# A change to a kernel

A Trainium2 kernel in raw Bass. Each change is traced through the code before it is run; then its result is given, and at the end why.

## The inputs

The reference program's inputs, by name, type and shape:

~~~text
x: float32 [8, 100, 512]
ctx_2048: float32 [8, 361, 512]
g_xattn: float32 [1]
g_ffn: float32 [1]
L0_xattn_Wq: float32 [512, 512]
L0_xattn_bq: float32 [512]
L0_xattn_Wkv: float32 [512, 1024]
L0_xattn_bkv: float32 [1024]
L0_xattn_Wp: float32 [512, 512]
L0_xattn_bp: float32 [512]
L0_ffn_Wg: float32 [16, 512]
L0_ffn_W1: float32 [16, 352, 512]
L0_ffn_W3: float32 [16, 352, 512]
L0_ffn_W2: float32 [16, 512, 352]
L0_ffn_Ws1: float32 [704, 512]
L0_ffn_Ws3: float32 [704, 512]
L0_ffn_Ws2: float32 [512, 704]
~~~

## The kernel

This version passes the check below. Parts that the changes do not touch are left out, as marked.

~~~python
import math
from contextlib import ExitStack
import concourse.bass as bass
from concourse import mybir
def gated_xattn_moe_kernel(
    nc: bass.Bass,
    x: bass.AP,
    ctx_t: bass.AP,
    g_xattn: bass.AP,
    g_ffn: bass.AP,
    wq: bass.AP,
    bq: bass.AP,
    wkv: bass.AP,
    bkv: bass.AP,
    wp: bass.AP,
    bp: bass.AP,
    wg_t: bass.AP,
    w_up: bass.AP,
    w_down: bass.AP,
    out: bass.AP,
):
    f32, bf16, i16 = mybir.dt.float32, mybir.dt.bfloat16, mybir.dt.int16
    u8, u16 = mybir.dt.uint8, mybir.dt.uint16
    ALU, ACT, AX = mybir.AluOpType, mybir.ActivationFunctionType, mybir.AxisListType
    P = 128
    NTOK, D = x.shape
    DC = D // P
    NKEY = ctx_t.shape[2]
    H, HD = 16, 32
    HG = P // HD
    NG = H // HG
    T = (NTOK + P - 1) // P
    TAIL = NTOK - (T - 1) * P
    KT = (NKEY + P - 1) // P
    KPAD = KT * P
    PAIRS = NKEY // 2
    PC = (PAIRS + P - 1) // P
    PPAD = PC * P
    VPAD = 2 * PPAD
    E = wg_t.shape[2]
    EX = w_up.shape[0]
    INTER = w_up.shape[2] // (2 * DC)
    IC = w_down.shape[2] // D
    IW = [min(P, INTER - P * c) for c in range(IC)]
    EG, TOPG, TOPK = 4, 2, 4
    SHARED = EX - E
    MAXT = (NTOK * TOPK - E) // P + E + 1
    MINT = NTOK * TOPK // P
    SU = SHARED * T
    PRE = 9
    POST = SU - PRE
    def shared_step(u):
        if u < PRE - T:
            return 0, u
        return (1, u - (PRE - T)) if u < PRE else (0, u - T)
    ADDED = [0, 4, 10, 16, 4 * T]
    POS_STEP = 3
    POS, TOT = 0, T * E
    LN_EPS = 1e-5
    QSCALE = 1.0 / math.sqrt(HD)
    LOG255 = math.log(255.0)
    BANK = 512
    NB = 3
    BLOCK_W = [PAIRS // NB + (1 if i < PAIRS % NB else 0) for i in range(NB)]
    BLOCK_A = [sum(BLOCK_W[:i]) for i in range(NB)]
    MAX_SPANS, MAX_BANK = [[(0, 0), (1, 0)], [(0, 1)], [(0, 2), (1, 1)], [(1, 2)]], [0, 2]
    EXP_SPANS, EXP_BANK = [[(0, i), (1, i)] for i in range(NB)], [3, 5]
    NM, NE, OUT_BANK = len(MAX_SPANS), len(EXP_SPANS), 7
    ctx = ExitStack()
    with ctx:
        def sb(name, shape, dt):
            return ctx.enter_context(nc.sbuf_tensor(name, shape, dt))
        def sem(name):
            return ctx.enter_context(nc.semaphore(name))
        key_parts = nc.dram_tensor("key_parts", [KPAD, H * P], bf16, kind="Internal").ap()
        expert_in = nc.dram_tensor("expert_in", [(MAXT + 1) * P, D], f32, kind="Internal").ap()
        expert_out = nc.dram_tensor("expert_out", [(MAXT + 1) * P, D], f32, kind="Internal").ap()
        ZEROED = [(expert_in, a) for a in range(MAXT + 1)]
        ZEROED += [(expert_out, a) for a in range(MINT, MAXT + 1)]
        arena_a = sb("arena_a", [P, DC * KPAD + 3 * DC * D], f32)
        arena_b = sb("arena_b", [P, 4608], f32)
        x_sb = sb("x_sb", [P, T, D], f32)
        bias_rows = sb("bias_rows", [P, 3, D], f32)
        bv_col = sb("bv_col", [P, NG], f32)
        xt = sb("xt", [P, T * D], f32)
        q_t = sb("q_t", [P, H, T * P], bf16)
        v_q = sb("v_q", [P, 2 * PC, D], bf16)
# ... lines 88 to 92 left out
        ident = sb("ident", [P, P], f32)
# ... lines 94 to 145 left out
        before = sb("before", [P, E, E], f32)
        before_g = sb("before_g", [P, EG, EG], f32)
        ps = ctx.enter_context(nc.psum_tensor("ps", [P, 8, BANK], f32))
# ... lines 149 to 151 left out
        def bf_view(a, cols):
            return arena_a[:, a:a + cols // 2].bitcast(bf16)
# ... lines 154 to 157 left out
        NK = len(k_t)
# ... lines 159 to 161 left out
        def p_room(words):
            at[0] += words
            return arena_a[:, at[0] - words:at[0]]
        p_u8 = [p_room(PPAD // 2).bitcast(u8) for _ in range(NP8)]
        pt_u8 = [p_room(PPAD // 2).bitcast(u8) for _ in range(NT8)]
        p_t = [p_room(PPAD).bitcast(bf16).rearrange("p (c q) -> p c q", q=P) for _ in range(NPT)]
        UPC, DNC = 2 * DC * INTER, IC * D
        SLOT = UPC + DNC
        RING = 3
        def slot_for(n):
            return 0 if n == 0 else 1 + (n - 1) % RING
        x_rows = xt[:, 0:2 * D].rearrange("p (b d) -> p b d", b=2)
        xe_t = xt[:, 2 * D:4 * D].rearrange("p (b k q) -> p b k q", b=2, k=DC)
        y_rows = xt[:, 4 * D:6 * D].rearrange("p (b d) -> p b d", b=2)
        xn = arena_b[:, 0:T * D].rearrange("p (t d) -> p t d", t=T)
        v_f = arena_b[:, 0:KPAD]
        v_i = arena_b[:, KPAD:KPAD + PPAD].bitcast(i16).rearrange("p (j i) -> p j i", j=2)
        v_b = arena_b[:, KPAD:KPAD + PPAD].bitcast(bf16)
        v_fs = [v_f, xt[:, 0:KPAD]]
        x_t = xt[:, :].rearrange("p (k q) -> p k q", k=DC)
        attn = xt[:, :].rearrange("p (t d) -> p t d", t=T)
        zero_tile = xt[:, KPAD:KPAD + D]
        q_f32 = q_t[:, :, :].rearrange("p h q -> p (h q)").bitcast(f32)
        attn_t = q_f32[:, 0:DC * T * P].rearrange("p (k q) -> p k q", k=DC)
        x2_t = q_f32[:, DC * T * P:2 * DC * T * P].rearrange("p (k q) -> p k q", k=DC)
        y_sb = v_q[:, :, :].rearrange("p c d -> p (c d)").bitcast(f32)[:, 0:T * D].rearrange("p (t d) -> p t d", t=T)
        wp_sb = w_qkv[:, 0, :, :]
        h_act = proj_f
        h_mul = proj_d
        h_t = proj_r
# ... lines 192 to 199 left out
        NGATHER = 8
# ... lines 201 to 203 left out
        CTX_PIECE = 6 * P
# ... lines 205 to 209 left out
        s_xn = sem("normed_ready")
# ... lines 211 to 261 left out
        s_rows = sem("token_rows_ready")
        s_slots = sem("slots_ready")
        s_zero = sem("zeros_ready")
        s_ztile = sem("zero_tile_ready")
        s_xz = sem("expert_in_zeroed")
        s_scat = [sem(f"tokens_scattered_{j}") for j in range(TOPK)]
        s_win = [sem(f"weights_in_{i}") for i in range(RING + 1)]
        s_wready = sem("expert_weights_ready")
        s_xr = [sem("expert_rows_in_0"), sem("expert_rows_in_1")]
        s_xtr = sem("expert_rows_transposes_done")
        s_xec = sem("expert_rows_transposed_copied")
        s_h = sem("up_products_done")
        s_silu = sem("silu_done")
        s_hm = sem("hidden_ready")
        s_htr = sem("hidden_transposes_done")
        s_ht = sem("hidden_transposed_copied")
        s_y = sem("down_product_done")
        s_ya = sem("down_product_read")
        s_ys = [sem("expert_rows_out_0"), sem("expert_rows_out_1")]
# ... lines 281 to 288 left out
        s_sp = sem("sp_waits_passed")
        def rows_in(s, q):
            return 16 * (s // 2 + 1) if isinstance(s, int) else (s - q) * 8 + 16
        NV = (NKEY + BANK - 1) // BANK
        LEAD = 3
        FIRST = 2
        NP = T + KT
        def spread(a, shape):
            return a.unsqueeze(2).to_broadcast(shape)
        GT = HG * (T - 1) + 1
        NTILE = NG * GT
        LAST = (NG - 1) * GT
        HEADWISE = (HG - 2) * (T - 1)
        LAST_PLACES = [(NG - 1, (NG - 1) * HG + i // (T - 1), i % (T - 1)) for i in range(HEADWISE)]
# ... lines 303 to 306 left out
        def tile_place(n):
            if n >= LAST:
                return LAST_PLACES[n - LAST]
            g, r = divmod(n, GT)
            return (g, None, T - 1) if r == GT - 1 else (g, g * HG + r // (T - 1), r % (T - 1))
        COMPLETE = [LAST + LAST_PLACES.index((NG - 1, H - 1, t)) for t in range(T - 1)]
        LAST_TAIL = LAST + LAST_PLACES.index((NG - 1, None, T - 1))
        INV_LAG = 3
        INV_ORDER = sorted([(n, t) for t, n in enumerate(COMPLETE)] + [(LAST_TAIL, None)], key=lambda a: a[0])
        block = ctx.enter_context(nc.Block())
        @block.sync
        def _(sp):
            for t in range(T):
                rows = P if t < T - 1 else TAIL
                if t == T - 1:
                    sp.wait_ge(s_pad, 1)
                sp.dma_start(x_sb[0:rows, t, :], x[t * P:t * P + rows, :]).then_inc(s_x[t], 16)
                if t == FIRST - 1:
                    sp.dma_start(w_qkv[:, 0, :, :], wq.rearrange("(k p) n -> p k n", p=P)).then_inc(s_wq, 16)
# ... lines 326 to 347 left out
            KQ = 4
            KROWS = KPAD // KQ
            def load_key_rows(head, r):
                sp.dma_start_transpose(k_t[head % NK][:, r * KROWS:(r + 1) * KROWS].unsqueeze(1),
                                       key_parts[r * KROWS:(r + 1) * KROWS, head * P:(head + 1) * P]
                                       ).then_inc(s_kt[head % NK], 16)
            def load_keys(head):
                for r in range(KQ):
                    load_key_rows(head, r)
            def transpose_values(g):
                sp.wait_ge(s_vb, g + 1)
                sp.dma_start_transpose(v_q[:, :, g * P:(g + 1) * P], v_b).then_inc(s_vq, 16)
            GROUP_AT = {NV * (g + 1) + LEAD: g for g in range(NG)}
            for kt in range(KT):
                sp.wait_ge(s_parts, kt + 1)
                if kt < 2:
                    sp.wait_ge(s_fourth, kt + 1)
                sp.dma_start(key_parts[kt * P:(kt + 1) * P, :],
                             parts[:, (T + kt) % 2].rearrange("p h g d -> p (h g d)")).then_inc(s_kp[(T + kt) % 2], 16)
                if kt == 0:
                    sp.wait_ge(s_ztile, 1)
                for rows, a in ZEROED[len(ZEROED) * kt // KT:len(ZEROED) * (kt + 1) // KT]:
                    sp.dma_start(rows[a * P:(a + 1) * P, :], zero_tile).then_inc(s_xz, 16)
                if kt in GROUP_AT and kt < KT - 1:
                    transpose_values(GROUP_AT[kt])
            sp.wait_ge(s_kp[T % 2], 16 * ((KT + 1) // 2))
            sp.wait_ge(s_kp[(T + 1) % 2], 16 * (KT // 2))
            sp.wait_ge(s_proj, NP)
            load_keys(0)
            for g in range(NG - 1):
                if NV * (g + 1) + LEAD >= KT - 1:
                    transpose_values(g)
# ... lines 380 to 382 left out
            def transpose_p(n):
                sp.wait_ge(s_exp, NE * (n + 1))
                if n >= NT8:
                    sp.wait_ge(s_conv, n - NT8 + 1)
                sp.dma_start_transpose(pt_u8[n % NT8].bitcast(u16).rearrange("p (c q) -> p c q", q=P),
                                       p_u8[n % NP8].bitcast(u16)).then_inc(s_pt[n % NT8], 16)
            for n in range(NTILE):
                g, head, t = tile_place(n)
# ... lines 391 to 404 left out
            def load_weights(n):
                slot = slot_for(n)
                sp.dma_start(arena_a[:, slot * SLOT:slot * SLOT + UPC], w_up[n]).then_inc(s_win[slot], 16)
                sp.dma_start(arena_a[:, slot * SLOT + UPC:(slot + 1) * SLOT], w_down[n]).then_inc(s_win[slot], 16)
            def weights_ready(n):
                sp.wait_ge(s_win[slot_for(n)], 32 * (1 if n == 0 else (n - 1) // RING + 1))
                sp.sem_inc(s_wready, 1)
# ... lines 412 to 419 left out
            for n in range(4, EX):
# ... lines 421 to 424 left out
                else:
                    if leaves == SHARED:
                        sp.wait_ge(s_slots, 1)
                    e = leaves - SHARED
                    sp.wait_ge(s_y, sp.value_load(end_step[0:1, e:e + 1], min_val=1, max_val=PRE + MAXT))
                    sp.sem_inc(s_sp, 1)
                load_weights(n)
            weights_ready(EX - 2)
            weights_ready(EX - 1)
            for t in range(T):
                rows = P if t < T - 1 else TAIL
                sp.wait_ge(s_store, t + 1)
                sp.dma_start(out[t * P:t * P + rows, :], y_sb[0:rows, t, :]).then_inc(s_done, 16)
            sp.wait_ge(s_done, 16 * T)
        @block.tensor
        def _(pe):
            mm = nc.tensor.matmul
            def transpose_tile(src, t, done, copied, base, bank=0):
                if t >= 2:
                    pe.wait_ge(copied, base + t - 1)
                for k in range(DC):
                    last = nc.tensor.transpose(ps[:, bank + t % 2, k * P:(k + 1) * P],
                                               src[:, t, k * P:(k + 1) * P], ident[:, :])
                last.then_inc(done, 1)
            def project(j):
                if j == 0:
# ... lines 451 to 459 left out
                for k in range(DC):
                    src = x_t[:, k, j * P:(j + 1) * P] if j < T else ctx_sb[:, k, (j - T) * P:(j - T + 1) * P]
                    last = mm(ps[:, 2 + j % 2, :], src, w_qkv[:, 0 if j < T else 1, k, :],
                              start=(k == 0), stop=(k == DC - 1))
                last.then_inc(s_proj, 1)
            pe.wait_ge(s_ident, 1)
            for t in range(T):
                pe.wait_ge(s_xn, t + 1)
                transpose_tile(xn, t, s_tr, s_xt, 0)
                if t in (1, 2):
# ... lines 470 to 472 left out
            def make_values(v):
# ... lines 474 to 481 left out
                for k in range(DC):
                    last = mm(ps[:, 4 + v % 2, 0:w], w_qkv[:, 2, k, g * P:(g + 1) * P],
                              ctx_sb[:, k, c * BANK:c * BANK + w], start=(k == 0), stop=(k == DC - 1))
                last.then_inc(s_vps, 1)
            for kt in range(KT):
                project(T + kt)
# ... lines 488 to 505 left out
            def for_max(n, j):
                if not 0 <= n < NTILE:
                    return
                g, head, t = tile_place(n)
                if t == 0 and j == 0:
                    pe.wait_ge(s_kt[head % NK], 16 * 4 * (head // NK + 1))
                c = NM * n + j
                if c >= 2:
                    pe.wait_ge(s_max, c - 1)
                products(n, MAX_SPANS[j], MAX_BANK[c % 2]).then_inc(s_qa, 1)
            def for_exp(n, j):
                if not 0 <= n < NTILE:
                    return
                c = NE * n + j
                if c >= 2:
                    pe.wait_ge(s_exp, c - 1)
                products(n, EXP_SPANS[j], EXP_BANK[c % 2]).then_inc(s_qb, 1)
            def weigh_values(n):
                if not 0 <= n < NTILE:
                    return
                g, head, t = tile_place(n)
                a, w = (g * P, P) if head is None else (head * HD, HD)
                pe.wait_ge(s_conv, n + 1)
                if n:
                    pe.wait_ge(s_ao, n)
                for c in range(2 * PC):
                    last = mm(ps[:, OUT_BANK, 0:w], p_t[n % NPT][:, c, :], v_q[:, c, a:a + w],
                              start=(c == 0), stop=(c == 2 * PC - 1))
                last.then_inc(s_av, 1)
            pe.wait_ge(s_qt[0], 16 * ((T + 1) // 2))
            pe.wait_ge(s_qt[1], 16 * (T // 2))
# ... lines 537 to 556 left out
            def turn_attention(t):
                if t < T - 1:
                    pe.wait_ge(s_attn, t + 1)
                else:
                    pe.wait_ge(s_tout, 16 * HG)
                transpose_tile(attn, t, s_otr, s_ot, 0)
            def project_out(t):
                pe.wait_ge(s_ot, t + 1)
                if t >= 2:
                    pe.wait_ge(s_x1, t - 1)
                for k in range(DC):
                    last = mm(ps[:, 2 + t % 2, :], attn_t[:, k, t * P:(t + 1) * P], wp_sb[:, k, :],
                              start=(k == 0), stop=(k == DC - 1))
                last.then_inc(s_out, 1)
            def turn_normed(t):
                pe.wait_ge(s_xn, T + t + 1)
                transpose_tile(xn, t, s_tr, s_xt, T, 5)
            def route(r):
                pe.wait_ge(s_xt, T + r + 1)
                for k in range(DC):
                    last = mm(ps[:, 4, r * E:(r + 1) * E], x2_t[:, k, r * P:(r + 1) * P], wg_sb[:, k, :],
                              start=(k == 0), stop=(k == DC - 1))
                return last
# ... lines 580 to 610 left out
            def positions():
                pe.wait_ge(s_sel, 1)
                flat = lambda a: a.rearrange("p t e -> p (t e)")
                mm(ps[:, 0, POS:POS + T * E], upper[:, :], flat(sel[:, :, :]), start=True, stop=False)
                mm(ps[:, 0, POS:POS + T * E], ones[:, :], flat(sel_before[:, :, :]), start=False, stop=True)
                mm(ps[:, 0, TOT:TOT + E], ones[:, :], sel_total[:, :], start=True, stop=True).then_inc(s_pos, 1)
            def up(src, col, q, w):
                for k in range(DC):
                    last = mm(ps[:, 1 + 2 * q + w, 0:INTER], src(k),
                              arena_a[:, bass.ds(col + (w * DC + k) * INTER, INTER)],
                              start=(k == 0), stop=(k == DC - 1))
                return last
            def transpose_hidden(u, q):
                pe.wait_ge(s_hm, u + 1)
                if not isinstance(u, int) or u >= 1:
                    pe.wait_ge(s_ht, u)
                for c in range(IC):
                    last = nc.tensor.transpose(ps[0:IW[c], 5, c * P:(c + 1) * P],
                                               h_mul[:, q, c * P:c * P + IW[c]], ident[:, :])
                last.then_inc(s_htr, 1)
            def down(u, col, q):
                pe.wait_ge(s_ht, u + 1)
                if not isinstance(u, int) or u >= 2:
                    pe.wait_ge(s_ya, u - 1)
                for c in range(IC):
                    last = mm(ps[:, 6 + q, :], h_t[0:IW[c], q, c * P:(c + 1) * P],
                              arena_a[0:IW[c], bass.ds(col + UPC + c * D, D)], start=(c == 0), stop=(c == IC - 1))
                last.then_inc(s_y, 1)
            def transpose_rows(s, q):
                pe.wait_ge(s_xr[q], rows_in(s, q))
                if not isinstance(s, int) or s >= 1:
                    pe.wait_ge(s_xec, s)
                for k in range(DC):
                    last = nc.tensor.transpose(ps[:, 0, k * P:(k + 1) * P], x_rows[:, q, k * P:(k + 1) * P],
                                               ident[:, :])
                last.then_inc(s_xtr, 1)
            def shared(u, number, t, column_of, column_before):
                q = u % 2
                src = lambda k: x2_t[:, k, t * P:(t + 1) * P]
                if u >= 2:
                    pe.wait_ge(s_hm, number - 1)
                up(src, column_of, q, 0)
                if u:
                    transpose_hidden(number - 1, 1 - q)
                up(src, column_of, q, 1).then_inc(s_h, 1)
                if u:
                    down(number - 1, column_before, 1 - q)
            for u in range(PRE):
                part, t = shared_step(u)
                if u == POS_STEP:
                    positions()
                if u in (0, PRE - T):
                    pe.wait_ge(s_wready, part + 1)
                shared(u, u, t, part * SLOT, shared_step(max(u - 1, 0))[0] * SLOT)
            transpose_rows(0, 0)
            def column(s):
                return pe.value_load(weight_col[0:1, bass.ds(s, 1)], min_val=SLOT, max_val=RING * SLOT)
            def needed(s):
                return pe.value_load(weight_need[0:1, bass.ds(s, 1)], min_val=1, max_val=EX)
            def routed(s, q, col, need, col_before, look_up):
                u = PRE + s
                src = lambda k: xe_t[:, q, k, :]
                pe.wait_ge(s_wready, need)
                pe.wait_ge(s_xec, s + 1)
                pe.wait_ge(s_hm, u - 1)
                b = (PRE + q) % 2
                up(src, col, b, 0)
                found = look_up()
                transpose_hidden(u - 1, 1 - b)
                up(src, col, b, 1).then_inc(s_h, 1)
                transpose_rows(s + 1, 1 - q)
                down(u - 1, col_before, 1 - b)
                return found
            def pair(b, first):
                s0, s1 = b * 2, b * 2 + 1
                before = shared_step(PRE - 1)[0] * SLOT if first else column(s0 - 1)
                c0, need0 = column(s0), needed(s0)
                c1, need1 = routed(s0, 0, c0, need0, before, lambda: (column(s1), needed(s1)))
                routed(s1, 1, c1, need1, c0, lambda: None)
            pe.wait_ge(s_slots, 1)
            pairs = pe.value_load(n_pairs[0:1, 0:1], min_val=(MINT + 1) // 2, max_val=MAXT // 2)
            pair(0, True)
            with pe.Fori(1, pairs) as b:
# ... lines 694 to 700 left out
        def _(act):
            chain = [0]
            def link(ins):
                chain[0] += 1
                ins.then_inc(s_act, 1)
                act.wait_ge(s_act, chain[0])
            def copy_transposed(t, done, count, copied, dst, bank=0):
                act.wait_ge(done, count + t + 1)
                src = ps[:, bank + t % 2, :].rearrange("p (k q) -> p k q", k=DC)
                nc.scalar.copy(dst[:, :, t * P:(t + 1) * P], src).then_inc(copied, 1)
            def root(n, t):
                act.wait_ge(s_var, (n - 1) * T + t + 1)
                nc.scalar.activation(std[:, t:t + 1], std[:, t:t + 1], ACT.Sqrt).then_inc(s_std, 1)
            def spread_query(j):
                act.wait_ge(s_qint, j + 1)
                if j >= 2:
                    act.wait_ge(s_qt[j % 2], 16 * (j // 2))
                nc.scalar.copy(parts[:, j % 2].rearrange("p h g d -> p g h d"),
                               proj_i[:, j % 2, :].rearrange("p (h d) -> p h d", h=H).unsqueeze(1)
                               .to_broadcast([P, HG, H, HD])).then_inc(s_qi, 1)
# ... lines 721 to 733 left out
            def copy_values(v):
                g, c = divmod(v, NV)
                w = min(BANK, NKEY - c * BANK)
                act.wait_ge(s_vps, v + 1)
                if c == 0 and g >= 2:
                    act.wait_ge(s_vi, g - 1)
                nc.scalar.activation(v_fs[g % 2][:, c * BANK:c * BANK + w], ps[:, 4 + v % 2, 0:w], ACT.Identity,
                                     bias=bv_col[:, g:g + 1]).then_inc(s_vf, 1)
            act.wait_ge(s_small, 16 * 7)
            for kt in range(KT):
                j = T + kt
                act.wait_ge(s_kd, kt + 1)
                if kt < 2:
                    act.wait_ge(s_qt[j % 2], 16 * ((T + 1 - j % 2) // 2))
                else:
                    act.wait_ge(s_kp[j % 2], 16 * (kt // 2))
                nc.scalar.copy(parts[:, j % 2, :, 0, :], proj_d[:, j % 2, :].rearrange("p (h d) -> p h d", h=H)
                               ).then_inc(s_hi, 1)
                if kt > LEAD:
                    copy_values(kt - LEAD - 1)
                act.wait_ge(s_rest, kt + 1)
                nc.scalar.copy(parts[:, j % 2, :, 1, :], proj_r[:, j % 2, :].rearrange("p (h d) -> p h d", h=H)
                               ).then_inc(s_mid, 1)
            for v in range(KT - LEAD - 1, NG * NV):
                copy_values(v)
            act.wait_ge(s_small, 16 * 7)
            nc.scalar.activation(gates[:, :], gates[:, :], ACT.Tanh).then_inc(s_gate, 1)
            def exps(n):
                g, head, t = tile_place(n)
                step_of, sums = ((tail_step[:, g:g + 1], tail_sums[:, g, :]) if head is None else
                                 (q_step[:, head, t:t + 1], exp_sums[:, head, t, :]))
                act.wait_ge(s_bias, n + 1)
                if n >= NP8:
                    act.wait_ge(s_pt[(n - NP8) % NT8], 16 * ((n - NP8) // NT8 + 1))
                for j in range(NE):
                    a, w = BLOCK_A[j], BLOCK_W[j]
                    act.wait_ge(s_qb, NE * n + j + 1)
                    bank = EXP_BANK[(NE * n + j) % 2]
                    halves = p_u8[n % NP8].rearrange("p (i j) -> p j i", j=2)
# ... lines 773 to 775 left out
            def keep_output(n):
                g, head, t = tile_place(n)
                act.wait_ge(s_av, n + 1)
                if head is not None:
                    last = nc.scalar.copy(attn[:, t, head * HD:(head + 1) * HD], ps[:, OUT_BANK, 0:HD])
                else:
                    for j in range(HG):
                        own = slice(j * HD, (j + 1) * HD)
                        last = nc.scalar.copy(attn_tail[own, g, :], ps[own, OUT_BANK, own])
                last.then_inc(s_ao, 1)
            act.wait_ge(s_buf, NP8 + 1)
            act.wait_ge(s_tail, 16 * HG)
            for n in range(NTILE):
                exps(n)
                if n == 3:
                    act.wait_ge(s_vi, NG)
                if n >= 3:
                    keep_output(n - 3)
            def copy_attention(t):
                copy_transposed(t, s_otr, 0, s_ot, attn_t)
# ... lines 796 to 803 left out
            for t in range(T + 2):
# ... lines 805 to 808 left out
                else:
                    copy_transposed(t - 2, s_tr, T, s_xt, x2_t, 5)
            act.wait_ge(s_lgc, 1)
            nc.scalar.activation(score[:, :, :], logit[:, :, :], ACT.Exp).then_inc(s_sc, 1)
            def silu(u, q):
                act.wait_ge(s_h, u + 1)
                nc.scalar.activation(h_act[:, q, 0:INTER], ps[:, 1 + 2 * q, 0:INTER], ACT.Silu).then_inc(s_silu, 1)
            def copy_hidden(u, q):
                act.wait_ge(s_htr, u + 1)
                for c in range(IC):
                    last = nc.scalar.copy(h_t[0:IW[c], q, c * P:(c + 1) * P], ps[0:IW[c], 5, c * P:(c + 1) * P])
                last.then_inc(s_ht, 1)
            def copy_rows(s, q):
                act.wait_ge(s_xtr, s + 1)
                nc.scalar.copy(xe_t[:, q, :, :], ps[:, 0, :].rearrange("p (k q) -> p k q", k=DC)).then_inc(s_xec, 1)
            act.wait_ge(s_xz, 16 * len(ZEROED))
            for u in range(PRE):
                if u:
                    copy_hidden(u - 1, (u - 1) % 2)
                silu(u, u % 2)
            copy_rows(0, 0)
            def routed(s, q):
                copy_hidden(PRE + s - 1, (PRE + q + 1) % 2)
                silu(PRE + s, (PRE + q) % 2)
                copy_rows(s + 1, 1 - q)
            act.wait_ge(s_slots, 1)
            pairs = act.value_load(n_pairs[0:1, 0:1], min_val=(MINT + 1) // 2, max_val=MAXT // 2)
            with act.Fori(0, pairs) as b:
                for q in range(2):
                    routed(b * 2 + q, q)
            for u in range(PRE, SU):
                copy_hidden(pairs * 2 + u - 1, (u - 1) % 2)
                silu(pairs * 2 + u, u % 2)
            copy_hidden(pairs * 2 + SU - 1, 1)
        @block.vector
        def _(dve):
            v = nc.vector
            chain = [0]
            def link(ins):
                chain[0] += 1
                ins.then_inc(s_dve, 1)
                dve.wait_ge(s_dve, chain[0])
            def moments(n, t):
                link(v.bn_stats(stats[:, t, :], x_sb[:, t, :]))
                link(v.bn_aggr(mean_var[:, t, :], stats[:, t, :]))
                v.tensor_scalar_add(std[:, t:t + 1], mean_var[:, t, 1:2], LN_EPS).then_inc(s_var, 1)
            def normed(n, t):
                dve.wait_ge(s_std, (n - 1) * T + t + 1)
                link(v.reciprocal(std[:, t:t + 1], std[:, t:t + 1]))
                v.tensor_scalar(xn[:, t, :], x_sb[:, t, :], mean_var[:, t, 0:1],
                                std[:, t:t + 1], ALU.subtract, ALU.mult).then_inc(s_xn, 1)
            def read_projection(j):
                pf = proj_f[:, j % 2, :]
                dve.wait_ge(s_proj, j + 1)
                if j < T:
                    v.scalar_tensor_tensor(pf, ps[:, 2 + j % 2, :], QSCALE, bias_rows[:, 0, :],
                                           ALU.mult, ALU.add).then_inc(s_pf, 1)
                else:
                    v.tensor_tensor(pf, ps[:, 2 + j % 2, :], bias_rows[:, 1, :], ALU.add).then_inc(s_pf, 1)
# ... lines 868 to 880 left out
            def bound_values(v_):
                g, c = divmod(v_, NV)
                w = min(BANK, NKEY - c * BANK)
                vals = v_fs[g % 2]
                dve.wait_ge(s_vf, v_ + 1)
                v.tensor_reduce(v_part[:, c:c + 1], vals[:, c * BANK:c * BANK + w], AX.X, ALU.max,
                                apply_absolute_value=True).then_inc(s_vmax, 1)
# ... lines 888 to 936 left out
            for i in range(NP8):
                v.memset(p_u8[i].bitcast(f32)[:, NKEY // 4:PPAD // 2], 0.0).then_inc(s_buf, 1)
            dve.wait_ge(s_xz, 16 * len(ZEROED))
            v.memset(attn[:, T - 1, :], 0.0).then_inc(s_buf, 1)
            dve.wait_ge(s_buf, NP8 + 1)
# ... lines 942 to 944 left out
            def invert(inv, sums):
                link(v.tensor_reduce(inv, sums, AX.X, ALU.add))
                v.reciprocal(inv, inv).then_inc(s_inv, 1)
            def invert_tile(t):
                dve.wait_ge(s_exp, NE * (COMPLETE[t] + 1))
                invert(inv_sum[:, :, t], exp_sums[:, :, t, :])
            def invert_tails():
                dve.wait_ge(s_exp, NE * (LAST_TAIL + 1))
                invert(tail_inv[:, :], tail_sums[:, :, :])
            def maximum(n, j):
                blocks = MAX_SPANS[j]
                w = BLOCK_W[blocks[0][1]]
                dve.wait_ge(s_qa, NM * n + j + 1)
                bank = MAX_BANK[(NM * n + j) % 2]
                v.tensor_reduce(span_max[:, n % 2, j:j + 1], ps[:, bank:bank + len(blocks), 0:w], AX.XY, ALU.max
                                ).then_inc(s_max, 1)
# ... lines 961 to 992 left out
            def residual(t):
                dve.wait_ge(s_out, t + 1)
                link(v.tensor_tensor(proj_f[:, 0, :], ps[:, 2 + t % 2, :], bias_rows[:, 2, :], ALU.add))
                v.scalar_tensor_tensor(x_sb[:, t, :], proj_f[:, 0, :], gates[:, 0:1], x_sb[:, t, :],
                                       ALU.mult, ALU.add).then_inc(s_x1, 1)
                dve.wait_ge(s_x1, t + 1)
# ... lines 999 to 1008 left out
            def compare(a, n, tmp, eq):
                shape = [P, T, n, n]
                other, own = a.unsqueeze(2).to_broadcast(shape), a.unsqueeze(3).to_broadcast(shape)
                link(v.tensor_tensor(tmp, other, own, ALU.is_gt))
                link(v.tensor_tensor(eq, other, own, ALU.is_equal))
            def ranks(dst, n, mask, tmp, eq):
                link(v.tensor_tensor(eq, eq, mask.unsqueeze(1).to_broadcast([P, T, n, n]), ALU.mult))
                link(v.tensor_tensor(tmp, tmp, eq, ALU.add))
                link(v.tensor_reduce(dst, tmp, AX.X, ALU.add))
# ... lines 1018 to 1037 left out
            def compare_experts():
                compare(logit[:, :, :], E, rank_tmp, rank_eq)
            def rank_experts():
                ranks(rank[:, :, :], E, before[:, :, :], rank_tmp, rank_eq)
            def select():
                link(v.tensor_scalar(sel[:, :, :], rank[:, :, :], TOPK - 0.5, None, ALU.is_lt))
                link(v.tensor_scalar(sel[:, T - 1, :], sel[:, T - 1, :], valid[:, 0:1], None, ALU.mult))
                link(v.memset(sel_before[:, 0, :], 0.0))
                for t in range(1, T):
                    link(v.tensor_tensor(sel_before[:, t, :], sel_before[:, t - 1, :], sel[:, t - 1, :], ALU.add))
                v.tensor_tensor(sel_total[:, :], sel_before[:, T - 1, :], sel[:, T - 1, :], ALU.add).then_inc(s_sel, 1)
            def weigh_ranks():
                for j in range(TOPK):
                    link(v.scalar_tensor_tensor(pick[:, :, :], rank[:, :, :], float(j), score[:, :, :],
                                                ALU.is_equal, ALU.mult))
                    link(v.tensor_reduce(weight_j[:, j, :], pick[:, :, :], AX.X, ALU.add))
# ... lines 1054 to 1076 left out
            def place_weights():
                shape = [P, MAXT, E]
                link(v.tensor_tensor(past[:, :, :], end_tile[:, :].unsqueeze(1).to_broadcast(shape),
                                     tile_no[:, :].unsqueeze(2).to_broadcast(shape), ALU.is_le))
                link(v.tensor_reduce(tile_expert[:, :], past[:, :, :], AX.X, ALU.add))
                link(v.tensor_scalar(tile_expert[:, :], tile_expert[:, :], float(E - 1), None, ALU.min))
                link(v.tensor_scalar(weight_need[:, :], tile_expert[:, :], float(SHARED + 1), None, ALU.add))
                link(v.tensor_scalar(weight_col[:, :], tile_expert[:, :], 1.0 / RING, None, ALU.mult))
                link(v.tensor_scalar(tile_tmp[:, :], weight_col[:, :], -float(RING), float(SHARED), ALU.mult, ALU.add))
                link(v.tensor_tensor(tile_tmp[:, :], tile_tmp[:, :], tile_expert[:, :], ALU.add))
                v.tensor_scalar(weight_col[:, :], tile_tmp[:, :], float(SLOT), None, ALU.mult).then_inc(s_slots, 1)
            def gate(u, q):
                dve.wait_ge(s_silu, u + 1)
                if not isinstance(u, int) or u >= 2:
                    dve.wait_ge(s_htr, u - 1)
                v.tensor_tensor(h_mul[:, q, 0:INTER], ps[:, 2 + 2 * q, 0:INTER], h_act[:, q, 0:INTER],
                                ALU.mult).then_inc(s_hm, 1)
            def keep_shared(u, number):
                part, t = shared_step(u)
                dve.wait_ge(s_y, number + 1)
                if u < PRE and (part == 0 or t >= PRE - T):
                    v.tensor_copy(y_sb[:, t, :], ps[:, 6 + u % 2, :]).then_inc(s_ya, 1)
                else:
                    dve.wait_ge(s_ya, number)
                    v.tensor_tensor(y_sb[:, t, :], ps[:, 6 + u % 2, :], y_sb[:, t, :], ALU.add).then_inc(s_ya, 1)
            def keep_routed(s, q, stored):
                dve.wait_ge(s_y, PRE + s + 1)
                if stored is not None:
                    dve.wait_ge(s_ys[q], stored)
                v.tensor_copy(y_rows[:, q, :], ps[:, 6 + (PRE + q) % 2, :]).then_inc(s_ya, 1)
# ... lines 1107 to 1127 left out
            def keep_pair(b, first):
                gate(PRE + b * 2, PRE % 2)
                keep_routed(b * 2 - 1, 1, None if first else (b - 1) * 16)
                gate(PRE + b * 2 + 1, (PRE + 1) % 2)
                keep_routed(b * 2, 0, b * 16)
# ... lines 1133 to 1135 left out
            def add_gathered(n):
                t, j = divmod(n, TOPK)
                rows = P if t < T - 1 else TAIL
                dve.wait_ge(s_gat[n % NGATHER], 16 * (n // NGATHER + 1))
                if j:
                    dve.wait_ge(s_comb, n)
                v.scalar_tensor_tensor(y_sb[0:rows, t, :], gathered[0:rows, n % NGATHER, :],
                                       weight_j[0:rows, j, t:t + 1], y_sb[0:rows, t, :],
                                       ALU.mult, ALU.add).then_inc(s_comb, 1)
            def finish(t, kept):
                rows = P if t < T - 1 else TAIL
                dve.wait_ge(s_comb, (t + 1) * TOPK)
                dve.wait_ge(s_ya, kept)
                v.scalar_tensor_tensor(y_sb[0:rows, t, :], y_sb[0:rows, t, :], gates[0:rows, 1:2],
                                       x_sb[0:rows, t, :], ALU.mult, ALU.add).then_inc(s_store, 1)
            added, finished = 0, 0
            for k in range(POST):
# ... lines 1153 to 1160 left out
                if added < ADDED[k]:
                    dve.wait_ge(s_ya, pairs * 2 + u)
                while added < ADDED[k]:
                    add_gathered(added)
# ... lines 1165 to 1173 left out
        def _(pool):
            p = nc.gpsimd
            p.memset(x_sb[:, T - 1, :], 0.0).then_inc(s_pad, 1)
            p.memset(ctx_sb[:, :, NKEY:KPAD], 0.0).then_inc(s_pool, 1)
            p.memset(ident[:, :], 0.0).then_inc(s_pool, 1)
            pool.wait_ge(s_pool, 2)
            p.affine_select(out=ident[:, :], in_=ident[:, :], compare_op=ALU.not_equal, fill=1.0, base=0,
# ... lines 1181 to 1193 left out
            p.affine_select(out=valid[:, :], in_=ones[:, 0:1], compare_op=ALU.is_gt, fill=0.0, base=TAIL,
                            pattern=[[0, 1]], channel_multiplier=-1).then_inc(s_zero, 1)
            p.iota(iota_i[:, :], [[1, MAXT]], base=0, channel_multiplier=0).then_inc(s_zero, 1)
            pool.wait_ge(s_zero, 2)
            p.tensor_copy(tile_no[:, :], iota_i[:, :]).then_inc(s_zero, 1)
# ... lines 1199 to 1205 left out
            pool.wait_ge(s_proj, T)
            p.memset(zero_tile, 0.0).then_inc(s_ztile, 1)
            for kt in range(KT):
                j = T + kt
# ... lines 1210 to 1221 left out
            def normalise(i, done, t):
                pool.wait_ge(s_inv, i + 1)
                pool.wait_ge(s_ao, done + 1)
                inv = tail_inv[:, :] if t is None else inv_sum[:, :, t]
                p.tensor_scalar(inv, inv, 1e-8, None, ALU.max).then_inc(s_low, 1)
                pool.wait_ge(s_low, i + 1)
                if t is None:
                    p.tensor_tensor(attn_tail, attn_tail, spread(inv, [P, NG, HD]), ALU.mult).then_inc(s_tnorm, 1)
                else:
                    a = attn[:, t, :].rearrange("p (h d) -> p h d", h=H)
                    p.tensor_tensor(a, a, spread(inv, [P, H, HD]), ALU.mult).then_inc(s_attn, 1)
# ... lines 1233 to 1238 left out
                for i, (done, t) in enumerate(INV_ORDER):
                    if n == min(done + 3, max(done, NTILE - 2)):
                        normalise(i, done, t)
                if n == 12:
                    pool.wait_ge(s_wp, 16)
                    pool.wait_ge(s_vi, NG)
                if 12 <= n < 12 + DC:
                    p.tensor_scalar(wp_sb[:, n - 12, :], wp_sb[:, n - 12, :], v_step[:, n - 12:n - 11], None,
                                    ALU.mult).then_inc(s_wps, 1)
            pool.wait_ge(s_rows, 1)
            pool.wait_ge(s_xz, 16 * len(ZEROED))
            for n in range(T * TOPK):
                t, j = divmod(n, TOPK)
                rows = P if t < T - 1 else TAIL
                p.indirect_dma_start(out=expert_in, out_offset=bass.IndirectOffsetOnAxis(ap=slot_i[0:rows, j, t:t + 1], axis=0),
                                     in_=xn[0:rows, t, :], in_offset=None).then_inc(s_scat[j], 16)
            for j in range(TOPK):
                pool.wait_ge(s_scat[j], 16 * T)
            def load_rows(s, q):
                pool.dma_start(x_rows[:, q, :], expert_in[bass.ds(s * P, P), :]).then_inc(s_xr[q], 16)
            def store_rows(s, q):
                pool.wait_ge(s_ya, PRE + s + 1)
                pool.dma_start(expert_out[bass.ds(s * P, P), :], y_rows[:, q, :]).then_inc(s_ys[q], 16)
            load_rows(0, 0)
            load_rows(1, 1)
            pool.wait_ge(s_slots, 1)
            pairs = pool.value_load(n_pairs[0:1, 0:1], min_val=(MINT + 1) // 2, max_val=MAXT // 2)
            def move_pair(b, first):
                for q in range(2):
                    pool.wait_ge(s_xtr, b * 2 + q + 1)
                    load_rows(b * 2 + q + 2, q)
                    if not first:
                        store_rows(b * 2 + q - 2, q)
            move_pair(0, True)
            with pool.Fori(1, pairs) as b:
                move_pair(b, False)
            for q in range(2):
                store_rows(pairs * 2 - 2 + q, q)
            for q in range(2):
                pool.wait_ge(s_ys[q], pairs * 16)
                pool.sem_inc(s_all_out, 1)
            for n in range(T * TOPK):
# ... lines 1281 to 1287 left out
def kernel(**inputs):
# ... lines 1289 to 1292 left out
    P = 128
    a = {k: _np.asarray(v) for k, v in inputs.items()}
    x, ctx = a["x"], a["ctx_2048"]
    D = x.shape[-1]
    DC = D // P
    w1, w3, w2 = a["L0_ffn_W1"], a["L0_ffn_W3"], a["L0_ffn_W2"]
    E, I = w1.shape[:2]
# ... lines 1300 to 1302 left out
    IC = (I + P - 1) // P
    def up(w):
        return w.reshape(-1, I, DC, P).transpose(0, 3, 2, 1)
    def down(w):
        full = _np.zeros((w.shape[0], IC * P, D), w.dtype)
        full[:, :I] = w.transpose(0, 2, 1)
        return full.reshape(-1, IC, P, D).transpose(0, 2, 1, 3)
# ... lines 1310 to 1328 left out
    args = [nc.dram_tensor(f"in_{k}", v.shape, _mybir.dt.from_np(v.dtype), kind="ExternalInput").ap()
            for k, v in laid.items()]
    args.append(nc.dram_tensor("out_0", laid["x"].shape, _mybir.dt.float32, kind="ExternalOutput").ap())
# ... lines 1332 to 1335 left out
~~~

## The check

Each version is built for the chip and then run in the instruction-level simulator with its race detector on. The run must end, and the outputs must be finite and agree with the reference within bounds. A version can fail by a data race, a semaphore race, a deadlock, NaN or inf, wrong values, a read of memory that it has not written, or a refusal by the build. The simulator fills memory that was never written with NaN and refuses most reads of bytes that still belong to an earlier tile. The race detector takes semaphore waits and drains, with what follows from them, as order. Queue order serves between TensorE's matmuls and transposes, except in the row-tile case below; on another engine it does not order a compute instruction's write after an earlier compute instruction's read, whatever the distance. It also counts as data races, when nothing orders them, two engines on one PSUM bank and 32-partition quadrant, reads included; two matmuls from different row tiles of one tiling mode into one bank and quadrant; and two Pool instructions in which different Q7 cores both read or both write the same 16 partitions, the cores being counted from each operand's start partition. A wait on an engine's compute instruction covers its earlier compute instructions. Most reads of SBUF or PSUM bytes last written under another tensor's name are refused, padding included.

## Change 1, to the kernel above

~~~diff
--- before.py
+++ after.py
@@ -73,7 +73,7 @@
         def sem(name):
             return ctx.enter_context(nc.semaphore(name))
         key_parts = nc.dram_tensor("key_parts", [KPAD, H * P], bf16, kind="Internal").ap()
-        expert_in = nc.dram_tensor("expert_in", [(MAXT + 1) * P, D], f32, kind="Internal").ap()
+        expert_in = nc.dram_tensor("expert_in", [(MAXT + 1) * P, 2 * D], u16, kind="Internal").ap()
         expert_out = nc.dram_tensor("expert_out", [(MAXT + 1) * P, D], f32, kind="Internal").ap()
         ZEROED = [(expert_in, a) for a in range(MAXT + 1)]
         ZEROED += [(expert_out, a) for a in range(MINT, MAXT + 1)]
@@ -170,7 +170,8 @@
         RING = 3
         def slot_for(n):
             return 0 if n == 0 else 1 + (n - 1) % RING
-        x_rows = xt[:, 0:2 * D].rearrange("p (b d) -> p b d", b=2)
+        x_rows = xt[:, 0:2 * D].bitcast(u16).rearrange("p (b c) -> p b c", b=2)
+        x_turned = [a.bitcast(u16).rearrange("p (r q) -> p r q", q=P) for a in (xt[:, 6 * D:7 * D], arena_b[:, 8 * D:9 * D])]
         xe_t = xt[:, 2 * D:4 * D].rearrange("p (b k q) -> p b k q", b=2, k=DC)
         y_rows = xt[:, 4 * D:6 * D].rearrange("p (b d) -> p b d", b=2)
         xn = arena_b[:, 0:T * D].rearrange("p (t d) -> p t d", t=T)
@@ -179,6 +180,7 @@
         v_b = arena_b[:, KPAD:KPAD + PPAD].bitcast(bf16)
         v_fs = [v_f, xt[:, 0:KPAD]]
         x_t = xt[:, :].rearrange("p (k q) -> p k q", k=DC)
+        xn_halves = xt[:, :].bitcast(u16).rearrange("p (t h d) -> p t h d", t=T, h=2)
         attn = xt[:, :].rearrange("p (t d) -> p t d", t=T)
         zero_tile = xt[:, KPAD:KPAD + D]
         q_f32 = q_t[:, :, :].rearrange("p h q -> p (h q)").bitcast(f32)
@@ -268,7 +270,8 @@
         s_win = [sem(f"weights_in_{i}") for i in range(RING + 1)]
         s_wready = sem("expert_weights_ready")
         s_xr = [sem("expert_rows_in_0"), sem("expert_rows_in_1")]
-        s_xtr = sem("expert_rows_transposes_done")
+        s_half = sem("normed_halves_parted")
+        s_turn = [sem("expert_rows_turned_0"), sem("expert_rows_turned_1")]
         s_xec = sem("expert_rows_transposed_copied")
         s_h = sem("up_products_done")
         s_silu = sem("silu_done")
@@ -367,7 +370,8 @@
                 if kt == 0:
                     sp.wait_ge(s_ztile, 1)
                 for rows, a in ZEROED[len(ZEROED) * kt // KT:len(ZEROED) * (kt + 1) // KT]:
-                    sp.dma_start(rows[a * P:(a + 1) * P, :], zero_tile).then_inc(s_xz, 16)
+                    sp.dma_start(rows[a * P:(a + 1) * P, :],
+                                 zero_tile.bitcast(u16) if rows is expert_in else zero_tile).then_inc(s_xz, 16)
                 if kt in GROUP_AT and kt < KT - 1:
                     transpose_values(GROUP_AT[kt])
             sp.wait_ge(s_kp[T % 2], 16 * ((KT + 1) // 2))
@@ -636,14 +640,6 @@
                     last = mm(ps[:, 6 + q, :], h_t[0:IW[c], q, c * P:(c + 1) * P],
                               arena_a[0:IW[c], bass.ds(col + UPC + c * D, D)], start=(c == 0), stop=(c == IC - 1))
                 last.then_inc(s_y, 1)
-            def transpose_rows(s, q):
-                pe.wait_ge(s_xr[q], rows_in(s, q))
-                if not isinstance(s, int) or s >= 1:
-                    pe.wait_ge(s_xec, s)
-                for k in range(DC):
-                    last = nc.tensor.transpose(ps[:, 0, k * P:(k + 1) * P], x_rows[:, q, k * P:(k + 1) * P],
-                                               ident[:, :])
-                last.then_inc(s_xtr, 1)
             def shared(u, number, t, column_of, column_before):
                 q = u % 2
                 src = lambda k: x2_t[:, k, t * P:(t + 1) * P]
@@ -662,7 +658,6 @@
                 if u in (0, PRE - T):
                     pe.wait_ge(s_wready, part + 1)
                 shared(u, u, t, part * SLOT, shared_step(max(u - 1, 0))[0] * SLOT)
-            transpose_rows(0, 0)
             def column(s):
                 return pe.value_load(weight_col[0:1, bass.ds(s, 1)], min_val=SLOT, max_val=RING * SLOT)
             def needed(s):
@@ -678,7 +673,6 @@
                 found = look_up()
                 transpose_hidden(u - 1, 1 - b)
                 up(src, col, b, 1).then_inc(s_h, 1)
-                transpose_rows(s + 1, 1 - q)
                 down(u - 1, col_before, 1 - b)
                 return found
             def pair(b, first):
@@ -818,19 +812,29 @@
                 for c in range(IC):
                     last = nc.scalar.copy(h_t[0:IW[c], q, c * P:(c + 1) * P], ps[0:IW[c], 5, c * P:(c + 1) * P])
                 last.then_inc(s_ht, 1)
-            def copy_rows(s, q):
-                act.wait_ge(s_xtr, s + 1)
-                nc.scalar.copy(xe_t[:, q, :, :], ps[:, 0, :].rearrange("p (k q) -> p k q", k=DC)).then_inc(s_xec, 1)
+            def turn_rows(s, q):
+                act.dma_start_transpose(x_turned[q], x_rows[:, q, :]).then_inc(s_turn[q], 16)
+            def join_halves(s, q):
+                act.wait_ge(s_turn[q], rows_in(s, q))
+                nc.scalar.copy(xe_t[:, q, :, :].rearrange("p k q -> p (k q)").bitcast(u16)
+                               .rearrange("p (r h) -> p r h", h=2),
+                               x_turned[q].rearrange("p (h k) q -> p (k q) h", h=2)).then_inc(s_xec, 1)
             act.wait_ge(s_xz, 16 * len(ZEROED))
             for u in range(PRE):
                 if u:
                     copy_hidden(u - 1, (u - 1) % 2)
                 silu(u, u % 2)
-            copy_rows(0, 0)
+            for q in range(2):
+                act.wait_ge(s_xr[q], rows_in(q, q))
+                turn_rows(q, q)
+            join_halves(0, 0)
             def routed(s, q):
+                act.wait_ge(s_xec, s + 1)
+                act.wait_ge(s_xr[q], rows_in(s + 2, q))
                 copy_hidden(PRE + s - 1, (PRE + q + 1) % 2)
+                turn_rows(s + 2, q)
                 silu(PRE + s, (PRE + q) % 2)
-                copy_rows(s + 1, 1 - q)
+                join_halves(s + 1, 1 - q)
             act.wait_ge(s_slots, 1)
             pairs = act.value_load(n_pairs[0:1, 0:1], min_val=(MINT + 1) // 2, max_val=MAXT // 2)
             with act.Fori(0, pairs) as b:
@@ -839,6 +843,8 @@
             for u in range(PRE, SU):
                 copy_hidden(pairs * 2 + u - 1, (u - 1) % 2)
                 silu(pairs * 2 + u, u % 2)
+            for q in range(2):
+                act.wait_ge(s_turn[q], pairs * 16 + 16)
             copy_hidden(pairs * 2 + SU - 1, 1)
         @block.vector
         def _(dve):
@@ -1245,13 +1251,19 @@
                 if 12 <= n < 12 + DC:
                     p.tensor_scalar(wp_sb[:, n - 12, :], wp_sb[:, n - 12, :], v_step[:, n - 12:n - 11], None,
                                     ALU.mult).then_inc(s_wps, 1)
+            for t in range(T):
+                pool.wait_ge(s_xn, T + t + 1)
+                p.tensor_copy(xn_halves[:, t, :, :],
+                              xn[:, t, :].bitcast(u16).rearrange("p (d h) -> p h d", h=2)).then_inc(s_half, 1)
+            pool.wait_ge(s_half, T)
             pool.wait_ge(s_rows, 1)
             pool.wait_ge(s_xz, 16 * len(ZEROED))
             for n in range(T * TOPK):
                 t, j = divmod(n, TOPK)
                 rows = P if t < T - 1 else TAIL
                 p.indirect_dma_start(out=expert_in, out_offset=bass.IndirectOffsetOnAxis(ap=slot_i[0:rows, j, t:t + 1], axis=0),
-                                     in_=xn[0:rows, t, :], in_offset=None).then_inc(s_scat[j], 16)
+                                     in_=xn_halves[0:rows, t, :, :].rearrange("p h d -> p (h d)"),
+                                     in_offset=None).then_inc(s_scat[j], 16)
             for j in range(TOPK):
                 pool.wait_ge(s_scat[j], 16 * T)
             def load_rows(s, q):
@@ -1265,7 +1277,7 @@
             pairs = pool.value_load(n_pairs[0:1, 0:1], min_val=(MINT + 1) // 2, max_val=MAXT // 2)
             def move_pair(b, first):
                 for q in range(2):
-                    pool.wait_ge(s_xtr, b * 2 + q + 1)
+                    pool.wait_ge(s_turn[q], rows_in(b * 2 + q, q))
                     load_rows(b * 2 + q + 2, q)
                     if not first:
                         store_rows(b * 2 + q - 2, q)
~~~

### Trace

1. The diff, hunk by hunk.
   - `expert_in` becomes u16 `[.., 2 * D]`, with the same bytes per row.
   - `x_rows` is now a u16 view. `x_turned` is new, at `xt[6D:7D]` and `arena_b[8D:9D]`.
   - `xn_halves` is a u16 view of all of `xt`.
   - `s_xtr` goes; `s_half` and `s_turn[0..1]` come.
   - SP zeroes `expert_in` through a u16 view.
   - PE loses `transpose_rows` (bank 0, waits on `s_xr` and `s_xec`) and its two calls.
   - ACT gains `turn_rows` (DMA transpose) and `join_halves`, two waits in `routed`, and a final wait on `s_turn`.
   - Pool splits `xn` into halves, scatters them, and gates reloads on `s_turn`.

2. Constants. `D` = 512 from the one-bank projections, so `DC` = 4. `ADDED` has 5 entries, so `POST` = 5, `SU` = 14, and T = 7 with `SHARED` = 2. `xt` has 7D = 3584 columns and `arena_b` has 4608 = 9D. Both `x_turned` slots fit, and `xn` ends at 7D. No SBUF tensor is added, so space is unchanged.

3. Zeroing. Does `rows is expert_in` hold? `ZEROED` stores that same object, so yes. `zero_tile.bitcast(u16)` is [128, 1024], matching the row. The `expert_out` tiles keep f32.

4. Splitting. `xn[:, t, :].bitcast(u16).rearrange("p (d h) -> p h d", h=2)` is [128, 2, 512], as is `xn_halves[:, t]`. Any u16 is below 2^24, so even an fp32 path keeps it exact. Source and destination are both SBUF, legal for Pool. The slot written is `xt[tD:(t+1)D]`, which is `attn[:, t]`. Can PE still be reading it? Pool waits `s_xn >= T+t+1`. That increment follows `residual(t)`, which waits `s_out >= t+1`; PE's `project_out(t)` waits `s_ot >= t+1`, and ACT's copy behind that waits for the attention transposes of t. For t = 6 the transpose itself waits on `s_tout`. All reads of the slot are therefore behind it. Every partition of `xn[:, 6]` exists, since the `x_sb` tail is memset.

5. Scatter. Pool waits `s_half >= 7` before the DMA, so the sequencer is not trusted to cover its own writes. Each row sends 1024 u16: the low halves, then the high halves. `s_rows` and `s_xz` still precede it. `s_scat[j] >= 16*7` for all j precedes `load_rows(0, 0)`, so writing `xt[0:2D]` does not cut off a source read. Writes to `xe_t`, `x_turned[0]` and the first `y_rows` come later, behind `s_xr`, then ACT, then PE.

6. Transpose layout. Input is [128 tokens, 1024] and output [128, 8, 128], so `x_turned[p, r, q] = x_rows[q, 128r + p]`. Column 128r + p is half h, feature 128k + p, with r = 4h + k. `"p (h k) q -> p (k q) h"` gives element (128k+q, h); k has stride 128 and q stride 1, so they merge. The destination u16 index is 2(128k+q)+h, the f32 word `xe_t[p,k,q]` with its low half first. This restores the bits. The Trainium skill's DMA page requires a 2-byte dtype, an SBUF destination, a partition count in multiples of 16, and an HWDGE issuer; ACT with u16 and 128 partitions meets these. The joining copy is SBUF to SBUF and exact in fp32.

7. Could two transposing streams overlap, the silent corruption the same page warns of? SP's key, query, value and probability transposes feed attention through `s_kt`, `s_qt`, `s_vq` and `s_pt`. ACT's first transpose follows `s_xr`, which follows normalised rows that depend on finished attention. The printed SP instructions after that are plain weight and output DMAs. ACT is then the only transposing stream.

8. Counts on `s_turn`. The first turns give 16 each. `join_halves(0, 0)` waits 16.
   - b=0, q=0: ACT waits `s_xec >= 1` and `s_xr[0] >= 32`, issues turn 2, then join 1 waits `s_turn[1] >= (1-1)*8+16 = 16`.
   - b=0, q=1: `s_xec >= 2`, `s_xr[1] >= 32`, turn 3; join 2 waits `s_turn[0] >= 32`, which turn 2 brings.
   - b=5: q=0 waits `s_xec >= 11` and `s_xr[0] >= 112`; join 11 wants `s_turn[1] >= 96`; q=1 join 12 wants `s_turn[0] >= 112`.
   - End: each q has had 1 + pairs turns, so `pairs*16+16` is exact.

   Could increments from two DMAs mix? Turn s+2 is issued only after join s has waited for all of turn s. Load s+2 is issued only after Pool's wait for turn s, and load s+4 needs turn s+2, which itself waited for load s+2. One DMA is in flight per semaphore.

9. Buffer reuse. `x_turned[q]` is rewritten after `s_xec >= s+1`, so join s has finished reading. `x_rows[q]` is rewritten after `s_turn[q] >= 16b+16`. What of `xe_t[1-q]`, where join s+1 overwrites what PE step s-1 read? The removed `s_xtr` wait ordered that. Now `silu(PRE + s)` on ACT first waits `s_h >= PRE+s+1`, the completion of PE's step s products, later in PE order than step s-1. The join issues after that wait. PE reads behind `s_xec >= s+1`, which stays.

10. Other waits lost on PE. The removed `s_xec >= s` protected bank 0 alone. The up banks keep `s_hm >= u-1`, bank 5 keeps `s_ht`, and banks 6 and 7 keep `s_ya`. Overwriting `h_t[q]` waits `s_htr >= u+1`, whose transposes follow `down(u-2)` in PE order.

11. Can ACT's early wait deadlock? At `routed(2b+1)` it needs load 2b+3. Pool does that after `store_rows(2b-2)`, which needs `s_ya` PRE+2b-1. That needs `down` of row step 2b-2, in PE's `routed(2b-1)`, fed by ACT's `copy_hidden(PRE+2b-2)`, already issued in `routed(2b-1)`. DVE's gate before that keep needs `silu(PRE+2b-1)`, also already issued. At `routed(2b)` load 2b+2 sits behind store 2b-3, fed by work of ACT's `routed(2b-2)`. Neither closes a cycle. At the start, loads 0 and 1 both precede Pool's `s_slots` wait, so the wait for `s_xr[1]` adds no dependence on it.

12. The last trip. ACT turns rows 2·pairs and 2·pairs+1. Pool loads both, as before, and every `expert_in` tile was zeroed, so no unwritten byte is read. The last turn, of row 2·pairs+1, may run beside the gathers. Does anything else touch `arena_b[8D:9D]` or `xt[6D:7D]` then? The definitions of `gathered` and some scratch views are left out. Eight gathered rows of D fit in `arena_b[0:8D]`, but their placement is not printed, and no printed line touches these slots in that period.

13. Weighing. Shapes, half order, counts and the moved waits all close. The riskiest access is the join into `xe_t[1-q]`, closed by `act.wait_ge(s_h, u + 1)` in `silu`. The residue is an unseen alias of `arena_b[8D:9D]`, which would show as a data race. The forecast is a pass.

Verdict before the run: it passes the check (chance of passing: 80 in 100).

### Result

The version passed the check. It also gave the right result on a Trainium2 chip.

## Why change 1 passed

A near version failed with a semaphore race:

~~~text
SemaphoreRace: Pool (I-11232) waits for semaphore $197 expert_rows_turned >= 16, which can be met by Activation (I-8066) (incremented it to 16) and also by Activation (I-8068) (incremented it to 32): on hardware the wait may pass after either.
~~~

From that version to this one:

~~~diff
--- before.py
+++ after.py
@@ -272,5 +272,5 @@
         s_xr = [sem("expert_rows_in_0"), sem("expert_rows_in_1")]
         s_half = sem("normed_halves_parted")
-        s_turn = sem("expert_rows_turned")
+        s_turn = [sem("expert_rows_turned_0"), sem("expert_rows_turned_1")]
         s_xec = sem("expert_rows_transposed_copied")
         s_h = sem("up_products_done")
@@ -814,7 +814,7 @@
                 last.then_inc(s_ht, 1)
             def turn_rows(s, q):
-                act.dma_start_transpose(x_turned[q], x_rows[:, q, :]).then_inc(s_turn, 16)
+                act.dma_start_transpose(x_turned[q], x_rows[:, q, :]).then_inc(s_turn[q], 16)
             def join_halves(s, q):
-                act.wait_ge(s_turn, (s + 1) * 16)
+                act.wait_ge(s_turn[q], rows_in(s, q))
                 nc.scalar.copy(xe_t[:, q, :, :].rearrange("p k q -> p (k q)").bitcast(u16)
                                .rearrange("p (r h) -> p r h", h=2),
@@ -844,5 +844,6 @@
                 copy_hidden(pairs * 2 + u - 1, (u - 1) % 2)
                 silu(pairs * 2 + u, u % 2)
-            act.wait_ge(s_turn, pairs * 32 + 32)
+            for q in range(2):
+                act.wait_ge(s_turn[q], pairs * 16 + 16)
             copy_hidden(pairs * 2 + SU - 1, 1)
         @block.vector
@@ -1277,5 +1278,5 @@
             def move_pair(b, first):
                 for q in range(2):
-                    pool.wait_ge(s_turn, (b * 2 + q + 1) * 16)
+                    pool.wait_ge(s_turn[q], rows_in(b * 2 + q, q))
                     load_rows(b * 2 + q + 2, q)
                     if not first:
~~~

The easiest place to break is the completion count of the transposing DMAs. Before the Fori loop ACT issues two turns back to back, rows 0 and 1, and nothing makes the second wait for the first. In the loop turn s+2 is issued while turn s+1 may still be in flight.

With one `s_turn`, Pool's first wait was for 16. The message says that I-8066 (to 16) and I-8068 (to 32) could both meet it; these are likely turns 0 and 1. The Trainium skill states the rule behind it: two DMAs in flight on one semaphore can fill each other's count, so each in-flight slot needs its own. Pool could then have issued `load_rows(2, 0)` over `x_rows` slot 0 before turn 0 had read it. That consequence was not run.

Here `.then_inc(s_turn[q], 16)` gives each slot its own count, and `act.wait_ge(s_turn[q], rows_in(s, q))` and Pool's `pool.wait_ge(s_turn[q], rows_in(b * 2 + q, q))` read it. Within a slot, turn s+2 follows `act.wait_ge(s_xec, s + 1)`, hence join s, which waited for all of turn s. It also follows `act.wait_ge(s_xr[q], rows_in(s + 2, q))`, a load that Pool issues only after its own wait on turn s. One turn per semaphore is in flight.

The trace in hindsight. The forecast was right. Step 8 decided it: it ran the counts (16, 32, then 112 and 96 at b=5) and showed one DMA in flight per semaphore, which is what the near version lacked. Step 13 named the join into `xe_t[1-q]` as the riskiest access, while the near version's run points at the turn counts that step 8 had closed. Step 12 rested on unprinted placements of `gathered` and scratch views; the pass settles its doubt about `arena_b[8D:9D]` for the simulated run. Step 7 relied on the printed SP queue lines, some of which are left out.

To carry over. When an engine's handoff is replaced by DMAs that alternate between two slots, check whether two can be in flight on one semaphore, and that each slot's next DMA follows every wait on that slot's previous one, or the completion of that previous one.
